# A change to a kernel

A Trainium2 kernel in raw Bass. Each change is traced through the code before it is run; then its result is given, and at the end why.

## The inputs

From the reference program:

~~~python
kernel_name = 'mk_gnn_preln_d2_gnn_r8_844b83'
~~~

The reference program's inputs, by name, type and shape:

~~~text
x: float32 [6250, 512]
src: int32 [100000]
dst: int32 [100000]
edge_attr_8: float32 [100000, 8]
L0_gnn_W: float32 [512, 512]
L0_gnn_b: float32 [512]
L0_gnn_w_att_src: float32 [8, 64]
L0_gnn_w_att_dst: float32 [8, 64]
L1_gnn_W_self: float32 [512, 512]
L1_gnn_W_neigh: float32 [512, 512]
L1_gnn_bias: float32 [512]
L1_gnn_gamma: float32 [512]
L1_gnn_beta: float32 [512]
~~~

## The kernel

This version passes the check below. Parts that the changes do not touch are left out, as marked.

~~~python
import concourse.bass as bass
from concourse import mybir
from contextlib import ExitStack
F32 = mybir.dt.float32
F32R = mybir.dt.float32r
BF16 = mybir.dt.bfloat16
I32 = mybir.dt.int32
ALU = mybir.AluOpType
ACT = mybir.ActivationFunctionType
AX = mybir.AxisListType
N_NODES, N_EDGES, DIM, HEADS = 6250, 100000, 512, 8
HEAD_DIM = DIM // HEADS
P = 128
KC = DIM // P
NT = -(-N_NODES // P)
LAST_ROWS = N_NODES - (NT - 1) * P
CHUNKS = P // HEADS
TILES = -(-N_EDGES // (P * CHUNKS)) * CHUNKS
TPC = TILES // CHUNKS
CHUNK = TPC * P
PAIRS = TILES // 2
LAST_PAIR = (N_EDGES - 1) // (2 * P)
ROWS = TILES // 8
ROW_EDGES = 8 * P
FULL_ROWS = N_EDGES // ROW_EDGES
REST = N_EDGES - FULL_ROWS * ROW_EDGES
FULL_TILES = N_EDGES // P
BUCKETS = NT + 1
PAD_DST = 8000
BIG = 1e38
EPS = 1e-5
SLOPE = 0.2
# ... lines 33 to 35 left out
GW = 2 * DIM
EW = HEADS + 1
COUNT_STEPS, PLACE_STEPS = 8, 17
CODE = 512
def wait(eng, sem, value):
    if not (isinstance(value, int) and value <= 0):
        eng.wait_ge(sem, value)
def ring(buf, u, depth, width):
    return buf[:, bass.ds((u % depth) * width, width)]
def gnn_kernel(nc, x, src, dst, dist, w0t, b0, att_src, att_dst, wst, wnt, bias, gamma, beta, out):
    h_tab = nc.dram_tensor("h_tab", (NT * P, DIM), F32).ap()
    es_tab = nc.dram_tensor("es_tab", (NT * P, HEADS), F32).ap()
    x1_tab = nc.dram_tensor("x1_tab", (NT * P, DIM), F32).ap()
    h1_tab = nc.dram_tensor("h1_tab", (NT * P, DIM), F32).ap()
    dst_tab = nc.dram_tensor("dst_tab", (TILES * P, 1), I32).ap()
    src_tab = nc.dram_tensor("src_tab", (TILES * P, 1), I32).ap()
    dist_tab = nc.dram_tensor("dist_tab", (TILES * P, HEADS), F32).ap()
    ctx = ExitStack()
    with ctx:
        def sb(name, shape, dt=F32):
            return ctx.enter_context(nc.sbuf_tensor(name, shape, dt))
        def sem(name):
            return ctx.enter_context(nc.semaphore(name))
# ... lines 59 to 68 left out
        row_b0 = sb("row_b0", [P, DIM])
        row_as = sb("row_as", [P, DIM])
        row_ad = sb("row_ad", [P, DIM])
        src_e = sb("src_e", [P, TILES + 2 * (RING + 1)], I32)
        src_g = sb("src_g", [P, TILES], I32)
        dst_e = sb("dst_e", [P, TILES])
        same = sb("same", [P, CHUNK + 1], BF16)
        ex_buf = sb("ex_buf", [P, TILES * EW])
        coef = sb("coef", [P, (TILES + 2) * HEADS])
        scan = sb("scan", [P, CHUNK])
        idx_ring = sb("idx_ring", [P, RING * 2], I32)
        xt = [sb(f"xt{k}", [P, DIM]) for k in range(2)]
        hn = [sb(f"hn{k}", [P, DIM]) for k in range(2)]
        hT = [sb(f"hT{k}", [P, DIM]) for k in range(2)]
        ho = [sb(f"ho{k}", [P, DIM]) for k in range(2)]
# ... lines 84 to 108 left out
        st_i = [sb(f"st_i{k}", [P, CHUNKS], I32) for k in range(2)]
# ... lines 110 to 113 left out
        one = sb("one", [1, P])
# ... lines 115 to 120 left out
        with nc.sbuf_tensor("edf", [P, 2 * CHUNK], F32) as edf:
            pass
        with nc.sbuf_tensor("msg", [P, WEIGHED * GW], F32) as msg:
# ... lines 124 to 126 left out
        mT = [sb(f"mT{k}", [P, DIM]) for k in range(2)]
        yo = [sb(f"yo{k}", [P, DIM]) for k in range(2)]
        g_ring = sb("g_ring", [P, RING * GW])
        ps = [ctx.enter_context(nc.psum_tensor(f"bank{b}", [P, 512], F32)) for b in range(8)]
        below = hn[0][0:64, 0:PAIRS]
        src_c = ex_buf[0:ROWS, 0:ROW_EDGES].bitcast(I32)
        dst_c = ex_buf[0:ROWS, ROW_EDGES:2 * ROW_EDGES].bitcast(I32)
        src_cf = ex_buf[0:ROWS, 2 * ROW_EDGES:3 * ROW_EDGES]
        dst_cf = ex_buf[0:ROWS, 3 * ROW_EDGES:4 * ROW_EDGES]
        dst_next = ex_buf[0:ROWS, 4 * ROW_EDGES:5 * ROW_EDGES].bitcast(I32)
        dist_c = edf[0:ROWS, 0:ROW_EDGES * HEADS]
        dst_s = scan[:, :].bitcast(I32)
# ... lines 139 to 145 stand in the diff
        w0 = g_ring[:, late:late + KC * DIM]
        ms, md = ([g_ring[:, late + (KC + 2 * q + k) * DIM:late + (KC + 2 * q + k + 1) * DIM] for k in range(2)]
                  for q in range(2))
        row_bias, row_gamma, row_beta = (scan[:, (2 * KC + q) * DIM:(2 * KC + q + 1) * DIM] for q in range(3))
        ones_r = cont[:, :]
        ex3 = ex_buf[:, :].rearrange("p (t h) -> p t h", h=EW)
        s_w = sem("s_w"); s_row = sem("s_row"); s_ec = sem("s_ec"); s_dist = sem("s_dist"); s_ds = sem("s_ds"); s_w1 = sem("s_w1")
        padded = sem("padded"); p_go = sem("p_go"); v_go = sem("v_go")
        k_id = sem("k_id"); k_cst = sem("k_cst"); k_cf = sem("k_cf")
        e_f = sem("e_f"); e_tr = sem("e_tr"); e_ev = sem("e_ev"); e_same = sem("e_same"); e_sg = sem("e_sg")
        b_mm = sem("b_mm"); b_cnt = sem("b_cnt"); b_tr = sem("b_tr"); b_row = sem("b_row"); b_code = sem("b_code")
        x_in = [sem(f"x_in{k}") for k in range(2)]
        h_out = [sem(f"h_out{k}") for k in range(2)]
        es_out = [sem(f"es_out{k}") for k in range(2)]
        a_st = sem("a_st"); a_mv = sem("a_mv"); a_sd = sem("a_sd"); a_rs = sem("a_rs"); a_nm = sem("a_nm")
        a_h0 = sem("a_h0"); a_tr = sem("a_tr"); a_hT = sem("a_hT"); a_mm = sem("a_mm"); a_hb = sem("a_hb")
        a_h = sem("a_h"); a_ms = sem("a_ms"); a_md = sem("a_md"); a_es = sem("a_es"); a_ed = sem("a_ed")
        d_split = sem("d_split")
        st_in = [sem(f"st_in{k}") for k in range(2)]
        eg_in = [sem(f"eg_in{k}") for k in range(2)]
        es_mv = [sem(f"es_mv{k}") for k in range(2)]
# ... lines 167 to 173 stand in the diff
        done_f0 = sem("done_f0"); done_a0 = sem("done_a0"); done_b0 = sem("done_b0")
        xl = [sem(f"xl{k}") for k in range(2)]
        x1_out = [sem(f"x1_out{k}") for k in range(2)]
        h1_out = [sem(f"h1_out{k}") for k in range(2)]
        f_r9 = sem("f_r9"); f_rr = sem("f_rr"); f_w = sem("f_w"); f_x1 = sem("f_x1"); f_st = sem("f_st")
        f_mv = sem("f_mv"); f_sd = sem("f_sd"); f_rs = sem("f_rs"); f_nm = sem("f_nm"); f_h1 = sem("f_h1")
        numbers = sem("numbers")
        in1 = sem("in1"); idx1 = sem("idx1"); hi1 = sem("hi1"); lo1 = sem("lo1")
        hot_f1 = sem("hot_f1"); hot_a1 = sem("hot_a1"); hot_b1 = sem("hot_b1")
        done_f1 = sem("done_f1"); done_a1 = sem("done_a1"); done_b1 = sem("done_b1")
# ... lines 184 to 197 left out
        def part_of_coef(first, n):
            return coef[:, first:first + n]
# ... lines 200 to 211 left out
        block = ctx.enter_context(nc.Block())
        def disorder(eng):
            eng.wait_ge(o_flag, 1)
            c = eng.value_load(flag[0:1, 0:1], min_val=0, max_val=N_EDGES)
            return eng.snap(c)
        def sort_tiles(eng, body):
            body(0, P)
            with eng.Fori(1, FULL_TILES) as t:
                body(t, P)
            body(FULL_TILES, N_EDGES - FULL_TILES * P)
        def bounds(eng, d):
            c = eng.value_load(code[0:1, bass.ds(d, 1)], min_val=0, max_val=LAST_PAIR * CODE + LAST_PAIR)
            lo = nc.s_assert_within(c // CODE, 0, LAST_PAIR, skip_runtime_bounds_check_because="a count of pairs")
            hi = nc.s_assert_within(c % CODE, 0, LAST_PAIR, skip_runtime_bounds_check_because="a count of pairs")
            return eng.snap(lo), eng.snap(hi)
        def rest_of(eng, lo, hi, body):
            with eng.If(lo < hi):
                with eng.Fori(lo + 1, hi + 1) as u:
                    body(u)
                eng.nop()
            eng.nop()
        def second_then_rest(eng, lo, hi, second, between, body, after=None, end=None, last=None):
            second_pair = nc.s_assert_within(lo + 1, 1, LAST_PAIR, skip_runtime_bounds_check_because="lo < hi")
            def if_second(step):
                with eng.If(lo < hi):
                    step()
                    eng.nop()
                eng.nop()
# ... lines 240 to 243 left out
            with eng.If(lo + 1 < hi):
                with eng.Fori(lo + 2, hi + 1) as u:
                    body(u)
                eng.nop()
            eng.nop()
# ... lines 249 to 252 left out
        def node_tiles(eng, body, peeled=2):
            for d in range(peeled):
                body(d, d % 2)
            with eng.Fori(peeled // 2, NT // 2 - 1) as j:
# ... lines 257 to 260 left out
        def tiles_by_two(eng, body):
            body(0, 0, 0)
            body(1, 1, 0)
            with eng.Fori(1, NT // 2) as j:
                body(2 * j, 0, j)
                body(2 * j + 1, 1, j)
            body(NT - 1, 0, NT // 2)
        def from_tile(d, first):
            return not isinstance(d, int) or d >= first
        def in_tiles(d):
            return not isinstance(d, int) or 0 <= d < NT
        def tile_done(eng, d, lo, done_f, done_b):
            eng.wait_ge(done_f, d)
            eng.wait_ge(done_b, lo + WORK)
# ... lines 275 to 280 stand in the diff
                n, rest = FULL_ROWS * ROW_EDGES * width, REST * width - skip
                sp.dma_start(part[0:FULL_ROWS, :],
# ... lines 283 to 307 stand in the diff
                sp.wait_ge(c_v[0], COUNT_STEPS * t + 1)
                sp.dma_start(dst_col[0:n, :], column(dst, t, n)).then_inc(c_in[0], 16)
            def feed_place(t, n):
                for q in range(3):
                    wait(sp, c_o[q], 16 * t)
                sp.wait_ge(c_v[1], PLACE_STEPS * t + 1)
                sp.dma_start(dst_col[0:n, :], column(dst, t, n)).then_inc(c_in[1], 16)
                sp.dma_start(src_col[0:n, :], column(src, t, n)).then_inc(c_src, 16)
                sp.dma_start(dist_col[0:n, :], dist[bass.ds(t * P, n), :]).then_inc(c_dist, 16)
            fallen = disorder(sp)
            with sp.If(fallen > 0):
# ... lines 319 to 325 left out
                edge_rows(dst_c, dst_sorted, 1, s_ec)
# ... lines 327 to 336 left out
            def load(i, k, n=P):
                sp.wait_ge(a_h0, i - 1)
                sp.dma_start(xt[k][0:n, :], x[bass.ds(i * P, n), :]).then_inc(x_in[k], 16)
# ... lines 340 to 349 left out
            def hand(j, k):
                sp.dma_start(st_i[k][:, :], src_g[:, bass.ds(j * CHUNKS, CHUNKS)]).then_inc(st_in[k], 16)
            def move(j, k, n):
                sp.wait_ge(eg_in[k], 16 * CHUNKS * (n + 1))
                sp.dma_start(es_all[:, bass.ds(j * P, P)], es_r[k][:, :]).then_inc(es_mv[k], 16)
            hand(0, 0)
            hand(1, 1)
            sp.wait_ge(e_ev, 20)
            with sp.Fori(0, TPC // 2 - 1) as j:
# ... lines 359 to 362 left out
            move(TPC - 3, 0, TPC // 2 - 1)
            hand(TPC - 1, 0)
            move(TPC - 2, 1, TPC // 2 - 1)
            move(TPC - 1, 0, TPC // 2)
            with sp.Fori(0, PAIRS // RING) as i:
                for k in range(RING):
                    sp.wait_ge(g_in[k], 32 * (i + 1))
                    sp.sem_inc(in0, 1)
            sp.sem_inc(in0, AHEAD - 1)
            sp.dma_start(ws.rearrange("p (k n) -> p k n", k=KC),
                         wst.rearrange("(k p) n -> p k n", p=P)).then_inc(s_w1, 16)
# ... lines 374 to 389 stand in the diff
            pool.iota(first_i[:, :], pattern=[[P, NT + 1]], base=0, channel_multiplier=0).then_inc(k_cst, 1)
            pool.iota(thr_i[:, :], pattern=[[0, 1]], base=0, channel_multiplier=P).then_inc(k_cst, 1)
            pool.wait_ge(k_id, 2)
            pool.affine_select(out=ident[:, :], in_=ident[:, :], compare_op=ALU.not_equal, fill=1.0, base=0,
                               pattern=[[-1, P]], channel_multiplier=1).then_inc(k_id, 1)
            pool.affine_select(out=pick_last[:, :], in_=pick_last[:, :], compare_op=ALU.not_equal, fill=1.0,
                               base=1 - P, pattern=[[0, 64]], channel_multiplier=1).then_inc(k_id, 1)
            def place(t, n):
                pool.wait_ge(c_v[1], PLACE_STEPS * (t + 1))
# ... lines 399 to 407 left out
            pool.wait_ge(s_row, 48)
            def products(i, k, n):
                pool.wait_ge(a_h, i + 1)
                wait(pool, a_es, i - 1)
                pool.tensor_tensor(ms[k][:, :], ho[k][:, :], row_as[:, :], ALU.mult).then_inc(a_ms, 1)
                wait(pool, a_ed, i - 1)
                pool.tensor_tensor(md[k][:, :], ho[k][:, :], row_ad[:, :], ALU.mult).then_inc(a_md, 1)
# ... lines 415 to 417 left out
            def group(k, n):
                pool.wait_ge(st_in[k], 16 * (n + 1))
                wait(pool, es_mv[k], 16 * n)
                pool.sem_inc(p_go, 1)
                for c in range(CHUNKS):
# ... lines 423 to 427 left out
            with pool.Fori(1, TPC // 2) as j:
                group(0, j)
                group(1, j)
            group(0, TPC // 2)
            def gathers(table, landed, idx_ready, used):
                def pair(i, m):
# ... lines 434 to 437 left out
                    for t in range(2):
                        pool.indirect_dma_start(
                            g_ring[:, k * GW + t * DIM:k * GW + (t + 1) * DIM], None, table,
# ... lines 441 to 453 left out
        @block.scalar
        def _(act):
            def normalise(i, k, n):
                act.wait_ge(a_mv, i + 1)
                act.activation(sd[k][:, :], mv[k][:, 1:2], ACT.Sqrt, bias=eps_c[:, :]).then_inc(a_sd, 1)
                act.wait_ge(a_nm, i + 1)
                wait(act, a_tr, i - 1)
                act.activation(hn[k][:, :], xt[k][:, :], ACT.Relu, bias=nm[k][:, :],
                               scale=rs[k][:, :]).then_inc(a_h0, 1)
# ... lines 463 to 468 stand in the diff
                s = d + u
                act.wait_ge(d_tr, s + 2)
                act.wait_ge(d_mm, s + 1)
                act.copy(ohT_b[:, :], ps[2][:, 0:P].bitcast(BF16)).then_inc(d_cp, 1)
            def tile_d(d, k):
                lo, hi = bounds(act, d)
                step_d(d, lo)
# ... lines 476 to 494 stand in the diff
            def normalise0(d, k):
                act.wait_ge(f_rr, d + 1)
                wait(act, x1_out[k], 8 * (d - k))
                act.copy(rdeg[:, bass.ds(d, 1)], rr[k][:, HEADS:EW])
                for h in range(HEADS):
                    cols = slice(h * HEAD_DIM, (h + 1) * HEAD_DIM)
                    last = act.activation(hn[k][:, cols], ps[k][:, cols], ACT.Copy, scale=rr[k][:, h:h + 1])
                last.then_inc(f_w, 1)
            def sqrt0(d, k):
# ... lines 504 to 513 left out
            def tile0(d, k):
# ... lines 515 to 519 left out
                if from_tile(d, 2):
                    sqrt0(d - 2, k)
                    n = LAST_ROWS if isinstance(d, int) and d == NT - 1 else P
                    act.dma_start(xt[k][0:n, :], x[bass.ds(d * P, n), :]).then_inc(xl[k], 16)
# ... lines 524 to 542 left out
            def load_x1(d, k):
                act.dma_start(xt[k][:, :], x1_tab[bass.ds(d * P, P), :]).then_inc(x1l[k], 16)
# ... lines 545 to 551 left out
            def transposed1(d, k):
                act.wait_ge(m_htr, d + 1)
                wait(act, m_self, d - 1)
                act.copy(hT[k][:, :], ps[4][:, :]).then_inc(m_hT, 1)
                act.wait_ge(m_mtr, d + 1)
                wait(act, m_y, d - 1)
                act.copy(mT[k][:, :], ps[5][:, :]).then_inc(m_mT, 1)
# ... lines 559 to 575 left out
            def load_x1(d, k):
                act.dma_start(xt[k][:, :], x1_tab[bass.ds(d * P, P), :]).then_inc(x1l[k], 16)
            def between1(d, k, lo):
                if in_tiles(d - 4):
                    normalise1(d - 4, k)
                if in_tiles(d - 2):
                    transposed1(d - 2, k)
                    if in_tiles(d):
                        load_h1(d, k)
                if in_tiles(d - 5):
                    store1(d - 5, 1 - k)
                if in_tiles(d - 3):
                    load_x1(d - 3, 1 - k)
                    sqrt1(d - 3, 1 - k)
                if in_tiles(d - 1):
# ... lines 591 to 605 left out
            act.wait_ge(s_w1, 80)
        @block.tensor
        def _(pe):
# ... lines 609 to 611 left out
            mm(ps[4][0:1, 0:1], falls[0:ROWS, :], ones_c[0:ROWS, :], start=True, stop=True).then_inc(o_pe, 1)
# ... lines 613 to 627 left out
                sort_tiles(pe, look_up)
            pe.nop()
            pe.wait_ge(e_f, 2)
            n = 0
            for part in (dst_cf, src_cf):
                for q in range(2):
                    wait(pe, e_ev, n - 1)
                    for b in range(4):
                        t = part[:, (4 * q + b) * P:(4 * q + b + 1) * P]
                        last = pe.transpose(ps[4 + n % 2][:, b * ROWS:(b + 1) * ROWS], t, ident[0:ROWS, 0:ROWS])
# ... lines 638 to 655 stand in the diff
                for q in range(2):
                    wait(pe, e_ev, n - 1)
                    for h in range(4):
                        t = dist_c[:, b * P * HEADS + 4 * q + h:(b + 1) * P * HEADS:HEADS]
                        last = pe.transpose(ps[4 + n % 2][:, h * ROWS:(h + 1) * ROWS], t, ident[0:ROWS, 0:ROWS])
                    last.then_inc(e_tr, 1)
                    n += 1
            pe.wait_ge(e_ev, 4)
            mm(ps[6][0:64, 0:PAIRS], pick_last[:, :], dst_e[:, 1::2], start=True, stop=True).then_inc(b_mm, 1)
            pe.wait_ge(b_cnt, 1)
# ... lines 666 to 678 left out
                pe.wait_ge(d_red, s + 1)
                for i in range(2):
                    last = mm(ps[3][:, i * 3 * HEADS:(i + 1) * 3 * HEADS], ohT_b[:, i * P:(i + 1) * P],
                              ed3[:, bass.ds(d * 3 * HEADS, 3 * HEADS)], start=True, stop=True)
                last.then_inc(d_mm, 1)
            def tile_d(d, k):
                lo, hi = bounds(pe, d)
                step_d(d, lo)
                rest_of(pe, lo, hi, lambda u: step_d(d, u))
# ... lines 688 to 710 stand in the diff
                    last = pe.transpose(ps[g // 4 % 2][:, (j - g) * P:(j - g + 1) * P], scan[:, j * P:(j + 1) * P],
                                        ident[:, :])
# ... lines 713 to 719 stand in the diff
                return mm(ps[2 + k][:, 0:EW], one_hot[:, :], ex_buf[:, bass.ds((2 * u + t) * EW, EW)],
                          start=start, stop=True, skip_group_check=True)
            def first0(d, u, k):
                pe.wait_ge(msg0, u + 1)
                pe.wait_ge(hot_f0, d + 1)
                add0(k, oh_first[0], u, 0, True)
                add0(k, oh_first[1], u, 1, False).then_inc(done_f0, 1)
            def step0(u, k):
                pe.wait_ge(msg0, u + 1)
# ... lines 729 to 741 left out
            pe.wait_ge(s_w1, 80)
            def add1(k, one_hot, u, t, start):
                for part in (hi_r, lo_r):
                    last = mm(ps[k][:, :], one_hot[:, :], part[:, bass.ds((u % WORK) * GW + t * DIM, DIM)],
# ... lines 746 to 758 left out
            def transpose1(d, k):
                pe.wait_ge(hl[k], 8 * (d - k) + 16)
                wait(pe, m_hT, d)
                for c in range(KC):
# ... lines 763 to 766 left out
                for c in range(KC):
                    last = pe.transpose(ps[5][:, c * P:(c + 1) * P], hn[k][:, c * P:(c + 1) * P], ident[:, :])
                last.then_inc(m_mtr, 1)
            def own1(d, k):
# ... lines 771 to 773 left out
                for c in range(KC):
                    last = mm(ps[6 + k][:, :], hT[k][:, c * P:(c + 1) * P], ws[:, c * DIM:(c + 1) * DIM],
                              start=False, stop=False)
                last.then_inc(m_self, 1)
            def neighbours1(d, k):
                pe.wait_ge(m_mT, d + 1)
                for c in range(KC):
                    last = mm(ps[6 + k][:, :], mT[k][:, c * P:(c + 1) * P], wn[:, c * DIM:(c + 1) * DIM],
                              start=False, stop=(c == KC - 1))
                last.then_inc(m_y, 1)
            def tile1(d, k):
# ... lines 785 to 787 left out
                if in_tiles(d - 2):
                    own1(d - 2, k)
                def between():
                    if in_tiles(d - 2):
                        neighbours1(d - 2, k)
                    if in_tiles(d - 1):
                        transpose1(d - 1, 1 - k)
                second_then_rest(pe, lo, hi, lambda u: step1(u, k), between, lambda u: step1(u, k))
            node_tiles(pe, tile1, 4)
            own1(NT - 2, 1)
            neighbours1(NT - 2, 1)
            transpose1(NT - 1, 0)
            own1(NT - 1, 0)
            neighbours1(NT - 1, 0)
        @block.vector
# ... lines 803 to 810 stand in the diff
            copy(iota_f[:, :], iota_i[:, :])
            copy(first_f[:, :], first_i[:, :])
            copy(thr_f[:, :], thr_i[:, :])
            dve.wait_ge(k_id, 4)
            copy(ident_b[:, :], ident[:, :]).then_inc(k_cf, 1)
            dve.memset(ones_c[:, :], 1.0)
            dve.wait_ge(o_in, 64)
            tt(src_cf, dst_c, dst_next, ALU.is_gt).then_inc(o_v, 1)
            dve.wait_ge(o_v, 1)
            dve.tensor_reduce(falls[0:ROWS, :], src_cf, AX.X, ALU.add).then_inc(o_v, 1)
            dve.wait_ge(o_pe, 1)
            copy(flag[:, :], ps[4][0:1, 0:1]).then_inc(o_flag, 1)
            def one_hots(q, t, n, per_tile):
# ... lines 824 to 835 left out
                step(copy(dst_f, dst_col))
                step(ts(above[:, 0:BUCKETS], first_f[:, :], dst_f, None, ALU.is_le, ALU.add, accum_out=n_above))
                step(tt(hi_hot, above[:, 0:BUCKETS], above[:, 1:], ALU.subtract))
                step(ts(n_above, n_above, -float(P), float(P), ALU.mult, ALU.add))
                step(tt(lo_f, n_above, dst_f, ALU.add))
                step(ts(lo_hot, iota_f[:, :], lo_f, None, ALU.is_equal))
                return step
            def count(t, n):
                step = one_hots(0, t, n, COUNT_STEPS)
                dve.wait_ge(c_pe[0], t + 1)
                step(tt(table, table, ps[0][:, 0:BUCKETS], ALU.add))
            def look_up(t, n):
                step = one_hots(1, t, n, PLACE_STEPS)
                step(ts(diag, ident[:, :], dst_f, None, ALU.mult))
                dve.wait_ge(c_pe[1], 2 * t + 1)
                step(copy(lo_hotT, ps[1][:, 0:P]))
                dve.wait_ge(c_pe[1], 2 * t + 2)
                step(tt(picked, hi_hot, ps[2][:, 0:BUCKETS], ALU.mult))
                step(dve.tensor_reduce(base_f, picked, AX.X, ALU.add))
                step(ts(same_dst, ps[3][:, 0:P], dst_f, None, ALU.is_equal))
                step(tt(same_dst, same_dst, lower, ALU.mult))
                step(dve.tensor_reduce(rank_f, same_dst, AX.X, ALU.add))
                step(tt(place_f, base_f, rank_f, ALU.add))
                step(tt(table, table, ps[0][:, 0:BUCKETS], ALU.add))
                step(copy(place_i, place_f))
            with dve.If(disorder(dve) > 0):
                dve.memset(coef[:, :], 0.0).then_inc(o_v, 1)
# ... lines 863 to 866 left out
                ts(lower, iota_f[:, :], float(P), thr_f[:, :], ALU.mult, ALU.is_lt)
                ts(upper, iota_f[:, :], float(P), thr_f[:, :], ALU.mult, ALU.is_gt)
                sort_tiles(dve, count)
                dve.wait_ge(c_sum, 1)
                copy(totals, ps[2][:, 0:BUCKETS]).then_inc(o_v, 1)
                dve.wait_ge(o_v, 4)
                dve.tensor_tensor_scan(sums, ones_m[:, 0:BUCKETS], totals, 0.0, ALU.mult, ALU.add).then_inc(o_v, 1)
                dve.wait_ge(o_v, 5)
                tt(sums, sums, totals, ALU.subtract).then_inc(o_v, 1)
                dve.wait_ge(o_v, 6)
                tt(table, sums, ps[1][:, 0:BUCKETS], ALU.add).then_inc(c_start, 1)
# ... lines 878 to 881 left out
            copy(dst_cf, dst_c).then_inc(e_f, 1)
            copy(src_cf, src_c).then_inc(e_f, 1)
            n = 0
            for part in (dst_e, src_e):
                for q in range(2):
                    dve.wait_ge(e_tr, n + 1)
                    o = part[:, 0:TILES].rearrange("p (a b) -> p b a", b=8)[:, 4 * q:4 * q + 4, :]
                    copy(o, ps[4 + n % 2][:, 0:4 * ROWS].rearrange("p (b a) -> p b a", b=4)).then_inc(e_ev, 1)
                    n += 1
            dve.wait_ge(e_ev, 4)
            copy(src_g[:, :].rearrange("p (j c) -> p j c", c=CHUNKS),
                 src_e[:, 0:TILES].rearrange("p (c j) -> p j c", c=CHUNKS)).then_inc(e_sg, 1)
            dve.wait_ge(s_row, 48)
            def stats(src_t, k, s_st, s_mv, d):
                dve.bn_stats(st[k][:, :], src_t).then_inc(s_st, 1)
                dve.wait_ge(s_st, d + 1)
                dve.sem_inc(v_go, 1)
                dve.bn_aggr(mv[k][:, :], st[k][:, :]).then_inc(s_mv, 1)
            def scale_and_shift(k, s_mv, s_sd, s_rs, s_nm, d):
                dve.wait_ge(s_sd, d + 1)
# ... lines 902 to 910 stand in the diff
                dve.wait_ge(a_mm, i + 1)
                wait(dve, h_out[k], 16 * n)
                wait(dve, a_md, i - 1)
                tt(ho[k][:, :], ps[2 + k][:, :], row_b0[:, :], ALU.add).then_inc(a_hb, 1)
                dve.wait_ge(a_hb, i + 1)
                stt(ho[k][:, :], ho[k][:, :], SLOPE, ho[k][:, :], ALU.mult, ALU.max).then_inc(a_h, 1)
            def head_sums(i, k, n):
                dve.wait_ge(a_ms, i + 1)
                wait(dve, es_out[k], 16 * n)
                dve.tensor_reduce(es_st[k][:, :], ms[k][:, :].rearrange("p (h e) -> p h e", h=HEADS), AX.X,
                                  ALU.add).then_inc(a_es, 1)
# ... lines 922 to 939 stand in the diff
            head_sums(NT - 1, 0, NT // 2)
            for b in range(8):
                for q in range(2):
                    dve.wait_ge(e_tr, n + 1)
                    o = coef[:, 0:TILES * HEADS].rearrange("p (a b h) -> p b h a", b=8, h=HEADS)[:, b, 4 * q:4 * q + 4, :]
                    copy(o, ps[4 + n % 2][:, 0:4 * ROWS].rearrange("p (h a) -> p h a", h=4)).then_inc(e_ev, 1)
                    n += 1
            dve.wait_ge(b_mm, 1)
            ts(below, ps[6][0:64, 0:PAIRS], thr_f[0:64, :], None, ALU.is_lt, ALU.add,
               accum_out=cnt[:, :]).then_inc(b_cnt, 1)
            dve.wait_ge(b_tr, 1)
            copy(bnd_f[:, :], ps[7][0:1, 0:64]).then_inc(b_row, 1)
            dve.wait_ge(b_row, 1)
            stt(code_f[:, 0:63], bnd_f[:, 0:63], float(CODE), bnd_f[:, 1:64], ALU.mult, ALU.add).then_inc(b_row, 1)
            dve.wait_ge(b_row, 2)
            copy(code[:, 0:63], code_f[:, 0:63]).then_inc(b_code, 1)
# ... lines 956 to 959 left out
            copy(parts[:, 0], nodes).then_inc(d_split, 1)
            dve.wait_ge(d_split, 1)
            tt(rest, nodes, parts[:, 0], ALU.subtract).then_inc(d_split, 1)
            dve.wait_ge(d_split, 2)
            copy(parts[:, 1], rest).then_inc(d_split, 1)
            dve.wait_ge(d_split, 3)
            tt(rest, rest, parts[:, 1], ALU.subtract).then_inc(d_split, 1)
            dve.wait_ge(d_split, 4)
            copy(parts[:, 2], rest).then_inc(d_split, 1)
            dve.wait_ge(s_ds, 16 * CHUNKS)
            tt(same[:, 1:CHUNK], dst_s[:, 1:CHUNK], dst_s[:, 0:CHUNK - 1], ALU.is_equal).then_inc(e_same, 1)
            copy(ends[:, 2:3], dst_s[:, 0:1])
            copy(ends[:, 3:4], dst_s[:, CHUNK - 1:CHUNK]).then_inc(e_same, 1)
            dve.wait_ge(e_same, 1)
            ts(same[:, 1:CHUNK], same[:, 1:CHUNK], 2 * BIG, -BIG, ALU.mult, ALU.add).then_inc(e_same, 1)
            dve.memset(same[:, 0:1], BIG)
            dve.memset(same[:, CHUNK:CHUNK + 1], BIG)
            dve.wait_ge(e_tr, 20)
            dve.memset(ed_e, 0.0).then_inc(d_zero, 1)
            dve.memset(ex3[:, :, HEADS:EW], 1.0)
            dve.memset(coef[:, TILES * HEADS:], 0.0)
            def new_numbers(d, k):
                ts(iod[k][:, :], iota_f[:, :], first_f[:, bass.ds(d, 1)], None, ALU.add).then_inc(numbers, 1)
# ... lines 983 to 990 left out
            def add_d(s, u):
                dve.wait_ge(d_mm, s + 2)
                wait(dve, d_add, s)
                dve.tensor_reduce(red[:, :].rearrange("p (i h) -> p i h", i=2),
                                  ps[3][:, 0:6 * HEADS].rearrange("p (i q h) -> p i h q", i=2, q=3), AX.X,
                                  ALU.add).then_inc(d_red, 1)
                dve.wait_ge(d_red, s + 2)
                o = ed_e[:, bass.ds(2 * u * HEADS, 2 * HEADS)]
                tt(o, o, red[:, :], ALU.add).then_inc(d_add, 1)
# ... lines 1000 to 1003 left out
                hot_d(d, lo, k)
                if not isinstance(d, int) or d >= 1:
                    add_d(d + lo - 1, lo)
                def body(u):
                    hot_d(d, u, k)
                    add_d(d + u - 1, u - 1)
                rest_of(dve, lo, hi, body)
            dve.sem_inc(d_red, 1)
            dve.wait_ge(d_zero, 1)
# ... lines 1013 to 1027 stand in the diff
                ins.then_inc(t_v, 1)
                dve.wait_ge(t_v, v[0])
            def forward(initial):
# ... lines 1031 to 1038 stand in the diff
            link(dve.memset(cont[:, :], -BIG))
            link(dve.memset(kl[:, :], -BIG))
            dve.wait_ge(t_pe, 1)
            link(copy(rows[:, :], ps[2][0:1, :]))
            first_mx, last_mx, first_d, last_d = (rows[:, q * P:(q + 1) * P] for q in range(4))
            link(tt(cont[:, HEADS:P], first_d[:, HEADS:P], last_d[:, 0:P - HEADS], ALU.is_equal))
            link(ts(cont[:, HEADS:P], cont[:, HEADS:P], 2 * BIG, -BIG, ALU.mult, ALU.add))
            link(tt(one[:, :], first_d, last_d, ALU.is_equal))
            link(ts(one[:, :], one[:, :], 2 * BIG, -BIG, ALU.mult, ALU.add))
            link(tt(kl[:, :], cont[:, :], one[:, :], ALU.min))
            for h in range(HEADS):
                last = dve.tensor_tensor_scan(outr[:, h::HEADS], kl[:, h::HEADS], last_mx[:, h::HEADS], -BIG,
                                              ALU.min, ALU.max)
            link(last)
            link(dve.memset(inits[0][:, :], -BIG))
            link(tt(inits[0][:, HEADS:P], cont[:, HEADS:P], outr[:, 0:P - HEADS], ALU.min))
            link(dve.memset(kl[:, :], -BIG))
            link(tt(kl[:, 0:P - HEADS], cont[:, HEADS:P], one[:, 0:P - HEADS], ALU.min))
            for h in range(HEADS):
                last = dve.tensor_tensor_scan(outr[:, h::HEADS][:, ::-1], kl[:, h::HEADS][:, ::-1],
                                              first_mx[:, h::HEADS][:, ::-1], -BIG, ALU.min, ALU.max)
# ... lines 1060 to 1089 stand in the diff
                   ring(g_ring, u, RING, GW).rearrange("p (a e) -> p a e", e=HEAD_DIM),
                   coef[:, bass.ds(2 * u * HEADS, 2 * HEADS)].unsqueeze(2).to_broadcast([P, 2 * HEADS, HEAD_DIM]),
                   ALU.mult).then_inc(msg0, 1)
            def hot_first(walk, d, u, k, bufs, ready, done):
                wait(dve, done, d)
                wait_numbers(walk, d)
                one_hot(bufs[0][:, :], k, u, 0)
                one_hot(bufs[1][:, :], k, u, 1).then_inc(ready, 1)
            def hot_rest(u, k, bufs, ready_a, ready_b, done_a, done_b):
                dve.wait_ge(done_a, u)
# ... lines 1100 to 1108 left out
            def moments0(d, k):
                dve.wait_ge(f_w, d + 1)
                dve.wait_ge(xl[k], 8 * (d - k) + 16)
                tt(hn[k][:, :], hn[k][:, :], xt[k][:, :], ALU.add).then_inc(f_x1, 1)
# ... lines 1113 to 1117 left out
            def tile0(d, k):
# ... lines 1119 to 1121 left out
                def between():
# ... lines 1123 to 1126 left out
                    if in_tiles(d + 1):
                        new_numbers(d + 1, 1 - k)
                def end():
                    if in_tiles(d + 1):
# ... lines 1131 to 1147 left out
            def new_pair1(u):
                dve.wait_ge(hi1, u + 1)
                tt(ring(lo_r, u, WORK, GW), ring(g_ring, u, RING, GW), ring(hi_r, u, WORK, GW).bitcast(F32),
                   ALU.subtract).then_inc(lo1, 1)
# ... lines 1152 to 1154 left out
            def final1(d, k):
                dve.wait_ge(n_yn, d + 1)
                tt(yo[k][:, :], yo[k][:, :], row_gamma[:, :], ALU.mult).then_inc(n_g, 1)
                dve.wait_ge(n_g, d + 1)
                tt(yo[k][:, :], yo[k][:, :], row_beta[:, :], ALU.add).then_inc(n_b, 1)
                dve.wait_ge(n_b, d + 1)
                dve.wait_ge(x1l[k], 8 * (d - k) + 16)
                tt(yo[k][:, :], yo[k][:, :], xt[k][:, :], ALU.add).then_inc(n_o, 1)
            def between1(d, k):
                if in_tiles(d - 3):
                    moments1(d - 3, 1 - k)
                if in_tiles(d - 4):
                    final1(d - 4, k)
                if in_tiles(d - 3):
                    scale_and_shift(1 - k, n_mv, n_sd, n_rs, n_nm, d - 3)
            def tile1(d, k):
# ... lines 1171 to 1176 left out
                def between():
                    between1(d, k)
                    if in_tiles(d + 1):
# ... lines 1180 to 1192 left out
def kernel(x, src, dst, edge_attr_8, L0_gnn_W, L0_gnn_b, L0_gnn_w_att_src, L0_gnn_w_att_dst,
# ... lines 1194 to 1197 left out
    arrays = {
        "x": np.asarray(x), "src": np.asarray(src), "dst": np.asarray(dst), "dist": np.asarray(edge_attr_8),
        "w0t": np.asarray(L0_gnn_W).T, "b0": np.asarray(L0_gnn_b),
        "att_src": np.asarray(L0_gnn_w_att_src).reshape(-1), "att_dst": np.asarray(L0_gnn_w_att_dst).reshape(-1),
# ... lines 1202 to 1208 left out
    out = nc.dram_tensor("out", (N_NODES, DIM), F32, kind="ExternalOutput").ap()
    gnn_kernel(nc, *args, out)
    return run_bass_kernel_spmd(nc, [arrays], core_ids=[0]).results[0]["out"]
~~~

## The check

Each version is built for the chip and then run in the instruction-level simulator with its race detector on. The run must end, and the outputs must be finite and agree with the reference within bounds. A version can fail by a data race, a semaphore race, a deadlock, NaN or inf, wrong values, a read of memory that it has not written, or a refusal by the build. The simulator fills memory that was never written with NaN and refuses most reads of bytes that still belong to an earlier tile.

## Change 1, to the kernel above

~~~diff
--- before.py
+++ after.py
@@ -139,7 +139,6 @@
         ed_e = edf[:, 0:CHUNK]
         es_all = edf[:, CHUNK:2 * CHUNK]
         fwd = edf[:, CHUNK:2 * CHUNK]
-        mx_e = edf[:, CHUNK:2 * CHUNK]
         ws = scan[:, 0:KC * DIM]
         wn = scan[:, KC * DIM:2 * KC * DIM]
         late = RING * GW - 2 * KC * DIM
@@ -167,7 +166,7 @@
         d_oh = sem("d_oh"); d_tr = sem("d_tr"); d_cp = sem("d_cp"); d_mm = sem("d_mm")
         d_red = sem("d_red"); d_add = sem("d_add"); d_zero = sem("d_zero")
         t_tr = sem("t_tr"); t_cp = sem("t_cp"); t_x = sem("t_x"); t_v = sem("t_v"); t_pe = sem("t_pe")
-        t_bt = sem("t_bt"); t_z = sem("t_z"); t_e = sem("t_e"); t_ex = sem("t_ex"); t_co = sem("t_co")
+        t_bt = sem("t_bt"); t_z = sem("t_z"); t_f = sem("t_f"); t_sum = sem("t_sum"); t_ex = sem("t_ex"); t_co = sem("t_co")
         g_in = [sem(f"g_in{k}") for k in range(RING)]
         in0 = sem("in0"); idx0 = sem("idx0"); msg0 = sem("msg0")
         hot_f0 = sem("hot_f0"); hot_a0 = sem("hot_a0"); hot_b0 = sem("hot_b0")
@@ -275,6 +274,8 @@
         def slot_free(eng, firsts, u, done_f, done_b):
             wait(eng, done_f, firsts)
             wait(eng, done_b, u)
+        def load_row(eng, row, of, signal):
+            eng.dma_start(row[:, :], of.rearrange("(a n) -> a n", a=1).to_broadcast([P, DIM])).then_inc(signal, 16)
         @block.sync
         def _(sp):
             def edge_rows(part, of, width, signal, skip=0):
@@ -283,25 +284,19 @@
                              of[skip:n + skip].rearrange("(r e) -> r e", r=FULL_ROWS)).then_inc(signal, 16)
                 sp.dma_start(part[FULL_ROWS:FULL_ROWS + 1, 0:rest],
                              of[n + skip:n + skip + rest].rearrange("(r e) -> r e", r=1)).then_inc(signal, 16)
+            sp.dma_start(xt[0][:, :], x[0:P, :]).then_inc(x_in[0], 16)
             sp.wait_ge(padded, 5)
             edge_rows(dst_c, dst, 1, o_in)
             edge_rows(dst_next, dst, 1, o_in, skip=1)
-            sp.dma_start(xt[0][:, :], x[0:P, :]).then_inc(x_in[0], 16)
-            sp.dma_start(w0[:, :].rearrange("p (k n) -> p k n", k=KC),
-                         w0t.rearrange("(k p) n -> p k n", p=P)).then_inc(s_w, 16)
             sp.dma_start(xt[1][:, :], x[P:2 * P, :]).then_inc(x_in[1], 16)
             def edge_loads(dst, src, dist):
                 edge_rows(src_c, src, 1, s_ec)
                 edge_rows(dist_c, dist.rearrange("e h -> (e h)"), HEADS, s_dist)
-                for row, of in ((row_b0, b0), (row_as, att_src), (row_ad, att_dst)):
-                    load_row(row, of, s_row)
                 for c in range(CHUNKS):
                     n = min(CHUNK, N_EDGES - c * CHUNK)
                     sp.dma_start(dst_s[c * HEADS:(c + 1) * HEADS, 0:n],
                                  dst[c * CHUNK:c * CHUNK + n].rearrange("(a n) -> a n", a=1)
                                  .to_broadcast([HEADS, n])).then_inc(s_ds, 16)
-            def load_row(row, of, signal):
-                sp.dma_start(row[:, :], of.rearrange("(a n) -> a n", a=1).to_broadcast([P, DIM])).then_inc(signal, 16)
             def column(of, t, n):
                 return of[bass.ds(t * P, n)].rearrange("(p a) -> p a", a=1)
             def feed_count(t, n):
@@ -374,16 +369,13 @@
             sp.dma_start(wn.rearrange("p (k n) -> p k n", k=KC),
                          wnt.rearrange("(k p) n -> p k n", p=P)).then_inc(s_w1, 16)
             for row, of in ((row_bias, bias), (row_gamma, gamma), (row_beta, beta)):
-                load_row(row, of, s_w1)
+                load_row(sp, row, of, s_w1)
             with sp.Fori(0, PAIRS // RING) as i:
                 for k in range(RING):
                     sp.wait_ge(g_in[k], 32 * (i + 1) + 32 * (PAIRS // RING))
                     sp.sem_inc(in1, 1)
         @block.gpsimd
         def _(pool):
-            pool.memset(dst_c, PAD_DST).then_inc(padded, 1)
-            pool.memset(src_c, 0).then_inc(padded, 1)
-            pool.memset(dst_next, PAD_DST).then_inc(padded, 1)
             pool.memset(ident[:, :], 0.0).then_inc(k_id, 1)
             pool.memset(pick_last[:, :], 0.0).then_inc(k_id, 1)
             pool.iota(iota_i[:, :], pattern=[[1, P]], base=0, channel_multiplier=0).then_inc(k_cst, 1)
@@ -463,6 +455,10 @@
                 act.wait_ge(a_tr, i + 1)
                 wait(act, a_mm, i - 1)
                 act.copy(hT[k][:, :], ps[k][:, :]).then_inc(a_hT, 1)
+            act.dma_start(w0[:, :].rearrange("p (k n) -> p k n", k=KC),
+                         w0t.rearrange("(k p) n -> p k n", p=P)).then_inc(s_w, 16)
+            for row, of in ((row_b0, b0), (row_as, att_src), (row_ad, att_dst)):
+                load_row(act, row, of, s_row)
             act.wait_ge(k_cf, 1)
             tiles_by_two(act, normalise)
             def step_d(d, u):
@@ -476,19 +472,26 @@
                 rest_of(act, lo, hi, lambda u: step_d(d, u))
             act.wait_ge(b_code, 1)
             node_tiles(act, tile_d)
+            e_by_group = ex3[:, :, 0:HEADS].rearrange("p (c j) h -> p j c h", j=TPC)
+            es_by_group = es_all.rearrange("p (j c h) -> p j c h", c=CHUNKS, h=HEADS)
             act.wait_ge(e_same, 3)
             for g in range(0, TPC, 4):
                 m = min(4, TPC - g)
+                act.wait_ge(t_x, g // 4 + 1)
+                act.copy(e_by_group[:, g:g + m], es_by_group[:, g:g + m])
                 act.wait_ge(t_tr, g // 4 + 1)
                 act.copy(scan[:, g * P:(g + m) * P], ps[g // 4 % 2][:, 0:m * P]).then_inc(t_cp, 1)
-            act.wait_ge(t_e, 1)
-            act.activation(ex3[:, :, 0:HEADS], ex3[:, :, 0:HEADS], ACT.Exp).then_inc(t_ex, 1)
             def stage(u, ready):
                 act.copy(idx_ring[:, bass.ds((u % RING) * 2, 2)], src_e[:, bass.ds(2 * u, 2)]).then_inc(ready, 1)
+            act.wait_ge(t_v, 22)
             for u in range(RING):
                 stage(u, idx0)
             for k in range(2):
                 act.dma_start(xt[k][:, :], x[k * P:(k + 1) * P, :]).then_inc(xl[k], 16)
+            for g in range(0, TPC, 4):
+                act.wait_ge(t_z, g // 4 + 1)
+                some = e_by_group[:, g:min(g + 4, TPC)]
+                act.activation(some, some, ACT.Exp).then_inc(t_ex, 1)
             def new_pair0(u):
                 act.wait_ge(in0, u + 1)
                 stage(u + RING, idx0)
@@ -638,18 +641,22 @@
                     last.then_inc(e_tr, 1)
                     n += 1
             pe.wait_ge(s_w, 16)
-            def project(i, k, n):
+            def transpose_in(i, k):
                 pe.wait_ge(a_h0, i + 1)
                 wait(pe, a_hT, i - 1)
                 for c in range(KC):
                     last = pe.transpose(ps[k][:, c * P:(c + 1) * P], hn[k][:, c * P:(c + 1) * P], ident[:, :])
                 last.then_inc(a_tr, 1)
+            def project(i, k, n):
+                if in_tiles(i + 1):
+                    transpose_in(i + 1, 1 - k)
                 pe.wait_ge(a_hT, i + 1)
                 wait(pe, a_hb, i - 1)
                 for c in range(KC):
                     last = mm(ps[2 + k][:, :], hT[k][:, c * P:(c + 1) * P], w0[:, c * DIM:(c + 1) * DIM],
                               start=(c == 0), stop=(c == KC - 1))
                 last.then_inc(a_mm, 1)
+            transpose_in(0, 0)
             tiles_by_two(pe, project)
             pe.wait_ge(s_dist, 32)
             for b in range(8):
@@ -688,23 +695,22 @@
             pe.wait_ge(b_code, 1)
             pe.sem_inc(d_cp, 1)
             node_tiles(pe, tile_d)
-            for k in range(2):
-                pe.wait_ge(es_mv[k], 16 * ((TPC + 1 - k) // 2))
             for g in range(0, TPC, 4):
+                pe.wait_ge(t_x, g // 4 + 1)
                 wait(pe, t_cp, g // 4 - 1)
                 for j in range(g, min(g + 4, TPC)):
                     last = pe.transpose(ps[g // 4 % 2][:, (j - g) * P:(j - g + 1) * P], es_all[:, j * P:(j + 1) * P],
                                         ident[:, :])
                 last.then_inc(t_tr, 1)
-            pe.wait_ge(t_v, 6)
+            pe.wait_ge(t_v, 5)
             for q in range(4):
                 last = pe.transpose(ps[2][0:1, q * P:(q + 1) * P], ends[:, q:q + 1], ident[:, :])
             last.then_inc(t_pe, 1)
-            pe.wait_ge(t_v, 20)
+            pe.wait_ge(t_v, 19)
             for q in range(2):
                 last = pe.transpose(ps[3][:, q:q + 1], inits[q][0:1, :], ident[0:1, 0:1])
             last.then_inc(t_pe, 1)
-            pe.wait_ge(t_v, 23)
+            pe.wait_ge(t_v, 22)
             for g in range(0, TPC, 4):
                 wait(pe, t_z, g // 4 - 1)
                 for j in range(g, min(g + 4, TPC)):
@@ -713,7 +719,7 @@
                 last.then_inc(t_bt, 1)
             pe.sem_inc(done_a0, 1)
             pe.sem_inc(done_b0, WORK)
-            pe.wait_ge(t_co, 1)
+            pe.wait_ge(t_co, -(-TPC // 4))
             def add0(k, one_hot, u, t, start):
                 mm(ps[k][:, :], one_hot[:, :], msg[:, bass.ds((u % WEIGHED) * GW + t * DIM, DIM)],
                    start=start, stop=True, skip_group_check=True)
@@ -803,8 +809,11 @@
         def _(dve):
             tt, ts, stt = nc.vector.tensor_tensor, nc.vector.tensor_scalar, nc.vector.scalar_tensor_tensor
             copy = nc.vector.tensor_copy
-            dve.memset(dist_c, 0.0).then_inc(padded, 1)
-            dve.memset(dst_s[96:P, :], PAD_DST).then_inc(padded, 1)
+            dve.memset(dst_c[96:ROWS, REST:], PAD_DST).then_inc(padded, 1)
+            dve.memset(dst_next[96:ROWS, REST - 1:], PAD_DST).then_inc(padded, 1)
+            dve.memset(src_c[96:ROWS, REST:], 0).then_inc(padded, 1)
+            dve.memset(dist_c[96:ROWS, REST * HEADS:], 0.0).then_inc(padded, 1)
+            dve.memset(dst_s[96:P, N_EDGES - (CHUNKS - 1) * CHUNK:], PAD_DST).then_inc(padded, 1)
             dve.memset(eps_c[:, :], EPS)
             dve.memset(src_e[:, TILES:], 0)
             dve.wait_ge(k_cst, 3)
@@ -902,9 +911,10 @@
                 dve.reciprocal(rs[k][:, :], sd[k][:, :]).then_inc(s_rs, 1)
                 dve.wait_ge(s_rs, d + 1)
                 stt(nm[k][:, :], mv[k][:, 0:1], -1.0, rs[k][:, :], ALU.mult, ALU.mult).then_inc(s_nm, 1)
-            def norm_stats(i, k, n):
+            def moments(i, k, n):
                 dve.wait_ge(x_in[k], 16 * (n + 1))
                 stats(xt[k][:, :], k, a_st, a_mv, i)
+            def shift(i, k):
                 wait(dve, a_h0, i - 1)
                 scale_and_shift(k, a_mv, a_sd, a_rs, a_nm, i)
             def head_terms(i, k, n):
@@ -922,18 +932,23 @@
                 dve.wait_ge(a_md, i + 1)
                 dve.tensor_reduce(ed_n[:, bass.ds(i * HEADS, HEADS)],
                                   md[k][:, :].rearrange("p (h e) -> p h e", h=HEADS), AX.X, ALU.add).then_inc(a_ed, 1)
-            norm_stats(0, 0, 0)
-            norm_stats(1, 1, 0)
+            moments(0, 0, 0)
+            shift(0, 0)
+            moments(1, 1, 0)
+            shift(1, 1)
             head_terms(0, 0, 0)
-            norm_stats(2, 0, 1)
+            moments(2, 0, 1)
             head_sums(0, 0, 0)
+            shift(2, 0)
             head_terms(1, 1, 0)
             with dve.Fori(1, NT // 2) as j:
-                norm_stats(2 * j + 1, 1, j)
+                moments(2 * j + 1, 1, j)
                 head_sums(2 * j - 1, 1, j - 1)
+                shift(2 * j + 1, 1)
                 head_terms(2 * j, 0, j)
-                norm_stats(2 * j + 2, 0, j + 1)
+                moments(2 * j + 2, 0, j + 1)
                 head_sums(2 * j, 0, j)
+                shift(2 * j + 2, 0)
                 head_terms(2 * j + 1, 1, j)
             head_sums(NT - 2, 1, NT // 2 - 1)
             head_terms(NT - 1, 0, NT // 2)
@@ -1013,15 +1028,30 @@
             dve.wait_ge(b_code, 1)
             node_tiles(dve, tile_d)
             add_d(NT - 1 + LAST_PAIR, LAST_PAIR)
-            for k in range(2):
-                dve.wait_ge(es_mv[k], 16 * ((TPC + 1 - k) // 2))
+            by_group = "p (c j h) -> p j c h"
+            e_by_group = ex3[:, :, 0:HEADS].rearrange("p (c j) h -> p j c h", j=TPC)
+            es_by_group = es_all.rearrange("p (j c h) -> p j c h", c=CHUNKS, h=HEADS)
+            ed_by_group = ed_e.rearrange(by_group, c=CHUNKS, h=HEADS)
             dve.wait_ge(d_add, NT + LAST_PAIR)
-            by_group = "p (c j h) -> p j c h"
-            tt(ex3[:, :, 0:HEADS].rearrange("p (c j) h -> p j c h", j=TPC),
-               es_all.rearrange("p (j c h) -> p j c h", c=CHUNKS, h=HEADS),
-               ed_e.rearrange(by_group, c=CHUNKS, h=HEADS), ALU.add).then_inc(t_x, 1)
-            dve.wait_ge(t_cp, -(-TPC // 4))
             dve.wait_ge(e_same, 3)
+            def forward_piece(g):
+                dve.wait_ge(t_cp, g // 4 + 1)
+                cols = slice(g * P, min(g + 4, TPC) * P)
+                dve.tensor_tensor_scan(fwd[:, cols], same[:, cols], scan[:, cols],
+                                       fwd[:, g * P - 1:g * P] if g else -BIG, ALU.min, ALU.max).then_inc(t_f, 1)
+                dve.wait_ge(t_f, g // 4 + 1)
+            for g in range(0, TPC, 4):
+                m = min(4, TPC - g)
+                sel = slice(g, g + m)
+                for k in range(2):
+                    dve.wait_ge(es_mv[k], 16 * ((g + m + 1 - k) // 2))
+                tt(es_by_group[:, sel], es_by_group[:, sel], ed_by_group[:, sel], ALU.add).then_inc(t_sum, 1)
+                dve.wait_ge(t_sum, g // 4 + 1)
+                block = es_all[:, g * P:(g + m) * P]
+                stt(block, block, SLOPE, block, ALU.mult, ALU.max).then_inc(t_x, 1)
+                if g:
+                    forward_piece(g - 4)
+            forward_piece(g)
             v = [0]
             def link(ins):
                 v[0] += 1
@@ -1031,8 +1061,6 @@
                 return dve.tensor_tensor_scan(fwd, same[:, 0:CHUNK], scan[:, :], initial, ALU.min, ALU.max)
             def backward(o, initial):
                 return dve.tensor_tensor_scan(o[:, ::-1], same[:, CHUNK:0:-1], fwd[:, ::-1], initial, ALU.min, ALU.max)
-            dve.wait_ge(t_x, 1)
-            link(forward(-BIG))
             link(copy(ends[:, 1:2], fwd[:, CHUNK - 1:CHUNK]))
             link(backward(fwd, -BIG))
             link(copy(ends[:, 0:1], fwd[:, 0:1]))
@@ -1060,30 +1088,29 @@
             link(last)
             link(dve.memset(inits[1][:, :], -BIG))
             link(tt(inits[1][:, 0:P - HEADS], cont[:, HEADS:P], outr[:, HEADS:P], ALU.min))
-            assert v[0] == 20
+            assert v[0] == 19
             dve.wait_ge(t_pe, 2)
             link(copy(init_c[:, :], ps[3][:, 0:2]))
             link(forward(init_c[:, 0:1]))
             link(backward(scan[:, :], init_c[:, 1:2]))
-            assert v[0] == 23
-            n_g4 = -(-TPC // 4)
-            for g in range(0, TPC, 4):
+            assert v[0] == 22
+            pieces = range(0, TPC, 4)
+            coef_by_group = coef[:, 0:TILES * HEADS].rearrange(by_group, c=CHUNKS, h=HEADS)
+            dve.wait_ge(e_ev, 20)
+            def weights(g):
+                sel = slice(g, min(g + 4, TPC))
+                dve.wait_ge(t_ex, g // 4 + 1)
+                tt(coef_by_group[:, sel], coef_by_group[:, sel], e_by_group[:, sel], ALU.mult).then_inc(t_co, 1)
+            for g in pieces:
                 m = min(4, TPC - g)
                 dve.wait_ge(t_bt, g // 4 + 1)
-                sel = slice(g, g + m)
-                tt(mx_e.rearrange(by_group, c=CHUNKS, h=HEADS)[:, sel],
+                tt(e_by_group[:, g:g + m], e_by_group[:, g:g + m],
                    ps[g // 4 % 2][:, 0:m * P].rearrange("p (j c h) -> p j c h", c=CHUNKS, h=HEADS),
-                   ed_e.rearrange(by_group, c=CHUNKS, h=HEADS)[:, sel], ALU.add).then_inc(t_z, 1)
-            dve.wait_ge(t_z, n_g4)
-            link(stt(mx_e, mx_e, SLOPE, mx_e, ALU.mult, ALU.max))
-            e8 = ex3[:, :, 0:HEADS]
-            link(stt(e8, e8, SLOPE, e8, ALU.mult, ALU.max))
-            tt(e8, e8, mx_e.rearrange("p (t h) -> p t h", h=HEADS), ALU.subtract).then_inc(t_e, 1)
-            dve.wait_ge(t_ex, 1)
-            c8 = coef[:, 0:TILES * HEADS].rearrange("p (t h) -> p t h", h=HEADS)
-            dve.wait_ge(e_ev, 20)
-            tt(c8, c8, e8, ALU.mult).then_inc(t_co, 1)
-            dve.wait_ge(t_co, 1)
+                   ALU.subtract).then_inc(t_z, 1)
+                if g:
+                    weights(g - 4)
+            weights(g)
+            dve.wait_ge(t_co, len(pieces))
             def weigh(u):
                 dve.wait_ge(in0, u + 1)
                 tt(ring(msg, u, WEIGHED, GW).rearrange("p (a e) -> p a e", e=HEAD_DIM),
~~~

### Trace

1. Hunks in order.
- `mx_e` view removed; `t_e` replaced by `t_f`, `t_sum`.
- `load_row` moves outward and takes an engine.
- SP: the `xt[0]` load goes ahead of `padded`; the `w0` and three row loads leave SP.
- Pool: three padding memsets removed.
- ACT: issues the `w0` and row loads; copies `es_all` to `ex3` per piece; stages after `t_v` 22; Exp per piece.
- PE: `project` splits off `transpose_in`, one tile ahead; `es_mv` waits become `t_x`; `t_v` thresholds drop to 5, 19, 22; `t_co` becomes 13.
- DVE: narrower memsets; `norm_stats` splits into `moments` and `shift`; leaky logits are formed before the max; the forward scan runs in pieces; subtract and weights run per piece.

2. Constants. NT=49, TILES=784, TPC=49, CHUNK=6272, ROWS=98, FULL_ROWS=97, REST=672. Pieces start at g=0,4,…,48: 13 pieces, the last with m=1.

3. Padding. Is any byte of `dst_c` left unwritten? DMA fills rows 0..96 and row 97 columns 0:672; `dst_c[96:ROWS, REST:]` fills row 97 from 672. `src_c` is the same. `dst_next` has rest=672-1=671, and its memset starts at 671. `dist_c` stops at 5376, where its memset starts. `dst_s` chunk 15 has 100000-94080=5920 edges on partitions 120..127; the memset starts at 5920 on 96..127. All are covered. Row 96 and the `dst_s` partitions 96..119 are written twice; five DVE increments meet `sp.wait_ge(padded, 5)` before any of those DMAs, so memset precedes DMA.

4. Moved loads. `xt[0]` shares nothing with the padding. `w0` lies in `g_ring`, whose gathers come much later; `s_w` receives 16 once, and `s_row` receives three 16s, with only the total 48 awaited. An ACT-issued DMA is HWDGE and does no cast here. The remaining printed `load_row` call passes `sp`.

5. PE pipelining. Could `transpose_in(i+1)` overwrite a bank still being copied? It waits `a_hT` ≥ i, so tiles 0..i-1 are copied, including i-1, the previous user of that bank. Trips: i=0 transposes tile 1; the last loop body, i=47, transposes 48; `project(48)` finds 49 outside `in_tiles`. Each tile is transposed once.

6. Does the lookahead deadlock with DVE? `mm(0)` needs `a_h0` ≥ 2, hence shift(1), which DVE issues before `head_terms(0)`. ACT's normalise(1) first finishes the copy of `hT` for tile 0, needing `a_tr` 1, already given by `transpose_in(0, 0)`. For j=1, `head_terms(2)` needs `a_h0` ≥ 4, and shift(3) precedes it. At the end `head_terms(47)` needs `a_h0` 49, and shift(48) precedes it. `head_terms(48)` needs no further tile. No cycle.

7. Does `head_sums` ahead of `shift` block? `head_sums(2j-1)` needs `a_ms` 2j from Pool, which needs `a_h` 2j from the earlier `head_terms(2j-1)` and `a_es` ≥ 2j-2, already counted. The issuer of the `es_out` stores is left out; what it can wait on concerns tile 2j-3, fully shifted. `moments` overwrites `mv[k]` only after the old scale_and_shift saw `s_sd`, so ACT's read is over. `nm[k]` stays guarded by `wait(dve, a_h0, i - 1)` in `shift`.

8. `es_mv` is now awaited at intermediate values. For g=0, m=4: k=0 gives 32, k=1 gives 32: moves 0,2 and 1,3. Last: 25 and 24 moves, matching 49 tiles. The Trainium skill's DMA page warns that two DMAs in flight on one semaphore can fill each other's count. Can moves n and n+1 of one k overlap? `move` waits `eg_in[k]` for group n+1, and `group` starts only after `wait(pool, es_mv[k], 16 * n)`. Moves on one k are therefore serial, and each threshold names one set of landings.

9. Piecewise logits and scan. `es_all` and `fwd` are the same bytes. Piece g: add, wait `t_sum`, leaky in place, `t_x`. PE transposes after `t_x`; ACT copies `es_by_group` into `ex3` after `t_x`, then awaits `t_tr` and copies PSUM to `scan` with `t_cp`. DVE's `forward_piece(g)` overwrites columns g·128 onward only after `t_cp` g//4+1. ACT is strict FIFO per the Trainium skill's ScalarE queue statement, so the unsignalled `ex3` copy is also finished then, and PE's read lies behind `t_tr`. The overwrite is ordered.

10. Values. Piece 0 starts from -BIG; later ones take `fwd[:, g*P-1:g*P]`, visible because each piece ends by waiting `t_f`. That is a [P,1] scalar like `init_c`. Column 0 of `same` is a memset ahead of the `d_zero` signal, which is awaited. Leaky with slope 0.2 is increasing and `ed` is constant within a destination, so the max of leaky(es+ed) equals leaky(max es + ed): same mathematics as the removed code.

11. Loop progress. DVE iteration g posts `t_x` for piece g, then waits on piece g-4, whose ACT and PE inputs are posted. PE waits `t_cp` g//4-1 for the bank, which is two pieces back. The chain drains at `forward_piece(48)`.

12. Link counts. The first link is gone: 20→19, 23→22, matching the asserts. PE's first threshold: `ends` column 1, backward, `ends` column 0, two memsets = 5. The final copy of `init_c`, forward and backward give 20, 21, 22; nothing increments past 22, and ACT and PE wait for exactly that.

13. Tail. Bank reuse in the back transposes waits `t_z` g//4-1; the first use of banks 0 and 1 follows `t_v` 22, behind `t_cp` 13. Subtract, Exp and weights chain through `t_z`, `t_ex`, `t_co`. `weights(g-4)` awaits a `t_ex` whose `t_z` is posted. The subtract has one PSUM input, three free dimensions as in the old code. `e_ev` 20 is awaited before `coef` is read. PE's `add0` and DVE's `weigh` wait `t_co` 13, so `msg`, laid over `edf`, is written after its last readers.

14. Early staging. Does releasing `idx0` before Exp hurt? ACT writes `idx_ring`, and gathers land in `g_ring`, whose `w0`, `ms`, `md` readers all precede `t_v` 22 by program order and `t_pe`. SP's `ws` load into `scan` comes after every layer 0 gather. The line freeing a gather slot is left out, but the `in0` and staging chain puts most of those gathers behind ACT's Exp loop, hence after nearly all `t_bt`; the last Exp waits `t_z` 13, so PE's reads of `scan` are over.

15. Forecast. No fault was found. The riskiest new access is `forward_piece` writing over `es_all` while PE and ACT still use it; `dve.wait_ge(t_cp, g // 4 + 1)` closes it. The intermediate `es_mv` waits are closed by the serial groups. The version should pass; the doubt left is in lines left out.

Verdict before the run: it passes the check (chance of passing: 86 in 100).

### Result

The version passed the check.

## Why change 1 passed

A near version failed with a data race:

~~~text
RaceCondition: Serialization hazard (Pool instruction with Q7 core 0 writing SBUF partitions 96-111 then Pool instruction with Q7 core 6 writing SBUF partitions 96-111): the earlier instruction is Pool instruction #7 and engine Pool is only synchronized with Pool instructions through #4 when the current instruction issues; two Q7 cores both reading, or both writing, the same 16 SBUF partitions at the same time can corrupt data and hang the Pool engine (seen on trn2 hardware). Make the Pool engine wait for the earlier instruction's completion before it issues the current one.
Earlier instruction:
[cut]
~~~

From that version to this one:

~~~diff
--- before.py
+++ after.py
@@ -377,7 +377,4 @@
         @block.gpsimd
         def _(pool):
-            pool.memset(dst_c[96:ROWS, REST:], PAD_DST).then_inc(padded, 1)
-            pool.memset(src_c[96:ROWS, REST:], 0).then_inc(padded, 1)
-            pool.memset(dst_next[96:ROWS, REST - 1:], PAD_DST).then_inc(padded, 1)
             pool.memset(ident[:, :], 0.0).then_inc(k_id, 1)
             pool.memset(pick_last[:, :], 0.0).then_inc(k_id, 1)
@@ -813,4 +810,7 @@
             tt, ts, stt = nc.vector.tensor_tensor, nc.vector.tensor_scalar, nc.vector.scalar_tensor_tensor
             copy = nc.vector.tensor_copy
+            dve.memset(dst_c[96:ROWS, REST:], PAD_DST).then_inc(padded, 1)
+            dve.memset(dst_next[96:ROWS, REST - 1:], PAD_DST).then_inc(padded, 1)
+            dve.memset(src_c[96:ROWS, REST:], 0).then_inc(padded, 1)
             dve.memset(dist_c[96:ROWS, REST * HEADS:], 0.0).then_inc(padded, 1)
             dve.memset(dst_s[96:P, N_EDGES - (CHUNKS - 1) * CHUNK:], PAD_DST).then_inc(padded, 1)
~~~

The easiest place to break was the padding. The change narrows it from whole views to a slice such as `dst_c[96:ROWS, REST:]`, whose start partition is 96. In the near version Pool wrote three of these slices, with no wait before `pool.memset(ident[:, :], 0.0)`, which starts at 0.

The message states the deciding rule: two Q7 cores both writing the same 16 partitions must be separated by a wait. Cores count from the operand's start, so core 0 serves 96-111 in a narrow memset and core 6 serves them in a full-height one. That is the message's pair of cores. The earlier instruction is one of the narrow memsets, since they are all that the diff takes off Pool and the race goes with them. The later one is likely the `ident` memset; the message as printed does not name the buffers. The Trainium skill's GPSIMD page agrees that consecutive Pool instructions are no barrier between cores.

Here `dve.memset(dst_c[96:ROWS, REST:], PAD_DST)` and its two companions run on the Vector engine, so no Q7 core takes part. The printed Pool compute instructions that remain all start at partition 0, which keeps each core on one block. The five DVE increments still meet `sp.wait_ge(padded, 5)` before the edge loads. Before the change, Pool wrote `dst_c` from partition 0, so core 6 served 96-97 there as well.

On a chip. No chip run of this version is shown, and a pass in the simulator leaves that open.

The trace in hindsight. The forecast was right. Step 3 decided the padding: it recounts 672, 671, 5376 and 5920 and ties the five memsets to `padded`. It did not ask why those memsets left Pool, which is the risk the near run exposes; step 1 only lists their removal. Steps 5 to 12 recount correctly, including thresholds 5, 19 and 22 and the `es_mv` values. Steps 7 and 14 leaned in part on left-out lines, the `es_out` stores and the freeing of gather slots; the pass settles those doubts for the simulator only.

To carry over. When a Pool write is narrowed to a slice starting at a different partition, check whether a neighbouring Pool instruction makes another Q7 core write the same 16 partitions without a wait; moving the slice to the Vector engine removes that pair.
